# A change to a kernel

A Trainium2 kernel in raw Bass. Each change is traced through the code before it is run; then its result is given, and at the end why.

## The inputs

From the reference program:

~~~python
kernel_name = 'mk_gnn_resnorm_d1_gnn_r16_6e1e0a'
~~~

The reference program's inputs, by name, type and shape:

~~~text
x: float32 [3125, 128]
src: int32 [103125]
dst: int32 [103125]
L0_gnn_Wq1: float32 [128, 512]
L0_gnn_bq1: float32 [512]
L0_gnn_Wk1: float32 [128, 512]
L0_gnn_bk1: float32 [512]
L0_gnn_Wv1: float32 [128, 512]
L0_gnn_bv1: float32 [512]
L0_gnn_Ws1: float32 [128, 512]
L0_gnn_bs1: float32 [512]
L0_gnn_Wq2: float32 [512, 256]
L0_gnn_bq2: float32 [256]
L0_gnn_Wk2: float32 [512, 256]
L0_gnn_bk2: float32 [256]
L0_gnn_Wv2: float32 [512, 256]
L0_gnn_bv2: float32 [256]
L0_gnn_Ws2: float32 [512, 128]
L0_gnn_bs2: float32 [128]
~~~

## The kernel

This version passes the check below. Parts that the changes do not touch are left out, as marked.

~~~python
from contextlib import ExitStack
import concourse.bass as bass
import concourse.mybir as mybir
F32 = mybir.dt.float32
F16 = mybir.dt.float16
BF16 = mybir.dt.bfloat16
I32 = mybir.dt.int32
ALU = mybir.AluOpType
ACT = mybir.ActivationFunctionType
AX = mybir.AxisListType
RMAX = bass.bass_isa.ReduceOp.max
N = 3125
TP = 125
NT = N // TP
C = 128
H1, H2 = 4, 2
E = 103125
CE = 125
NCH = E // CE
CG = 11
CP = NCH // CG
PT = 4
PW = PT * TP
PIECES = [(a, min(a + PW, N)) for a in range(0, N, PW)]
NP = len(PIECES)
# ... lines 26 to 28 left out
SA = 5
SB = N // SA
NB = 2
WR = NB * TP
WD = WR // SA
NW = -(-N // (2 * WD)) * 2
# ... lines 35 to 38 left out
BIG = 2.0 ** 100
SCALE = float(C) ** -0.5
TINY = 1e-30
NO_EDGE = 1e28
# ... lines 43 to 48 stand in the diff
    if not (isinstance(value, int) and value <= 0):
        eng.wait_ge(sem, value)
def tiles_of(p):
    return range(PIECES[p][0] // TP, PIECES[p][1] // TP)
def build(nc, x, src, dst, Wq1, bq1, Wk1, bk1, Wv1, bv1, Ws1, bs1,
          Wq2, bq2, Wk2, bk2, Wv2, bv2, Ws2, bs2, out):
    mask_dram = nc.dram_tensor("mask_scratch", (NW * WD, N), F32, kind="Internal").ap()
    hT_dram = nc.dram_tensor("hT_scratch", (NT, C, H1 * TP), F32, kind="Internal").ap()
    with ExitStack() as ctx:
# ... lines 58 to 63 stand in the diff
                return lay.enter_context(nc.sbuf_tensor(name, shape, dt))
            layer1 = {
                "featT": sb1("xT", [C, NT, 1, TP]),
                "KT": sb1("KT1", [C, H1, 2, N], F16),
                "V": sb1("V1", [TP, NT, H1, 2, C], F16),
                "v_back": sb1("v_back1", [C, H1 * C]),
                "Wq": sb1("Wq1_sb", [C, 1, H1 * C]),
                "Ws": sb1("Ws1_sb", [C, 1, H1 * C]),
                "bq": sb1("bq1_sb", [C, H1]),
                "bs": sb1("bs1_sb", [TP, H1 * C]),
# ... lines 74 to 80 stand in the diff
            layer2 = {
                "featT": sb2("hT", [C, NT, H1, TP]),
                "KT": sb2("KT2", [C, H2, 2, N], F16),
                "V": sb2("V2", [TP, NT, H2, 2, C], F16),
                "v_back": sb2("v_back2", [C, H2 * C]),
                "Wq": sb2("Wq2_sb", [C, H1, H2 * C]),
                "Ws": sb2("Ws2_sb", [C, H1, C]),
                "bq": sb2("bq2_sb", [C, H2]),
# ... lines 89 to 95 stand in the diff
    def __init__(self, nc, sb, sem, layer, H, KC, W, v_row, bias_cols, v_back, abs_w, up, bank, ident):
        self.nc, self.H, self.KC, self.W = nc, H, KC, W
        self.v_row, self.cols = v_row, bias_cols
        self.v_back, self.abs_w, self.bank, self.ident = v_back, abs_w, bank, ident
        self.top = sb(f"feature_max{layer}", [C, KC])
        self.top_b = sb(f"feature_max_b{layer}", [C, KC, C])
        self.abs_rows = sb(f"bias_rows{layer}", [C, 3, H * C])
        self.up = up
        names = ("abs_weights", "feature_bounds", "bounds_summed", "ratio", "root", "scales", "scale_columns", "scaled")
        (self.s_abs, self.s_top, self.s_bound, self.s_ratio, self.s_root, self.s_up, self.s_colp, self.s_scaled) = (
            sem(f"{n}_ready{layer}") for n in names)
    def magnitudes(self, act):
        for i in range(3):
            act.activation(self.abs_w[:, i, :, :], self.W[i][:, :, :], ACT.Abs).then_inc(self.s_abs, 1)
            act.activation(self.abs_rows[:, i, :], self.v_row[:, :] if i == 2 else self.abs_rows[:, i, :], ACT.Abs).then_inc(self.s_abs, 1)
    def root(self, act):
        act.wait_ge(self.s_ratio, 1)
        act.activation(self.up[:, 0, :], self.up[:, 0, :], ACT.Sqrt).then_inc(self.s_root, 1)
    def bounds(self, pe):
        pe.wait_ge(self.s_abs, 6)
        pe.wait_ge(self.s_top, 1)
        for i in range(3):
            for k in range(self.KC):
                last = pe.matmul(self.bank[i][:, 0:self.H * C], self.top_b[:, k, :], self.abs_w[:, i, k, :],
                                 start=k == 0, stop=k == self.KC - 1)
            last.then_inc(self.s_bound, 1)
    def columns(self, pe):
        pe.wait_ge(self.s_up, 1)
# ... lines 124 to 151 stand in the diff
            dve.tensor_tensor(w[:, :, :], w[:, :, :], factor, ALU.mult).then_inc(self.s_scaled, 1)
        dve.tensor_tensor(self.v_row[:, :], self.v_row[:, :], up[:, 2, :], ALU.mult).then_inc(self.s_scaled, 1)
# ... lines 154 to 160 stand in the diff
                         ident, xres, L, mask_dram):
    xT, KT, V = L["featT"], L["KT"], L["V"]
    with ExitStack() as ctx:
        def sb(name, shape, dt=F32):
            return ctx.enter_context(nc.sbuf_tensor(name, shape, dt))
        def sem(name):
            return ctx.enter_context(nc.semaphore(name))
        Wk_sb, Wv_sb = sb("Wk1_sb", [C, 1, H1 * C]), sb("Wv1_sb", [C, 1, H1 * C])
        bk_sb, bv_sb = sb("bk1_sb", [C, H1]), sb("bv1_sb", [C, H1 * C])
        work = sb("work", [C, 5 * 512])
        abs_w = work[:, 0:3 * H1 * C].rearrange("c (i k n) -> c i k n", i=3, k=1)
        k_now = work[:, 3 * H1 * C:].rearrange("c (i n) -> c i n", i=2)
        v_now = sb("v_now", [TP, 2, H1, C])
# ... lines 174 to 180 stand in the diff
        base = sb("base", [CE, NW])
        hot = sb("hot", [C, RING * (WR + 2 * HB)], BF16)
        row_hot = hot[0:CE, 0:RING * WR].rearrange("e (r n) -> e r n", r=RING)
        col_hot = hot[0:CE, RING * WR:].rearrange("e (r n) -> e r n", r=RING)
        up = hot[:, 0:2 * 3 * H1 * C].bitcast(F32).rearrange("c (i n) -> c i n", i=3)
# ... lines 186 to 195 left out
        steps_i = sb("steps_i", [1, NW], I32)
        starts_f, offs_f = sb("starts_f", [1, NW]), sb("offs_f", [1, NW])
        table = sb("table", [1, 3, NW], I32)
# ... lines 199 to 205 stand in the diff
        s_ends = [sem("dst_loaded"), sem("src_loaded")]
        s_x, s_wk, s_bias, s_late = (sem(n) for n in ("x_loaded", "weights_loaded", "bias_loaded", "late_loaded"))
        s_ident0, s_ident, s_const = sem("ident_zeroed"), sem("ident_ready"), sem("const_ready")
        s_dve = sem("dve_chain")
        s_xtp, s_xt = sem("xT_in_psum"), sem("xT_ready")
        s_kp, s_k = sem("key_in_psum"), sem("key_ready")
        s_vp, s_v = sem("value_in_psum"), sem("value_ready")
        s_ep, s_e = sem("ends_in_psum"), sem("ends_ready")
        s_span, s_all = sem("span_ready"), sem("span_reduced")
        s_table = sem("table_ready")
        s_hot, s_hot_free = sem("hot_ready"), sem("hot_free")
        s_cnt = sem("count_in_psum")
        s_none, s_log, s_masked = sem("none_ready"), sem("logarithm_ready"), sem("mask_ready")
# ... lines 219 to 225 stand in the diff
            eng.dma_start(ends_i[:, which, :], dram.rearrange("(p n) -> p n", p=CP)).then_inc(s_ends[which], 16)
        XG = 4
        x_groups = [range(a, min(a + XG, NT)) for a in range(0, NT, XG)]
        EG = 6
        e_groups = [(w, g, min(g + EG, CG)) for w in range(2) for g in range(0, CG, EG)]
        KB, VB, EB = (0, 1), (2, 3), (0, 1)
        with nc.Block() as block:
            @block.sync
            def _(sp):
                ends_in(sp, 0, dst)
                sp.dma_start(xres[:, :, :], x.rearrange("(t p) c -> p t c", p=TP)).then_inc(s_x, 16)
                ends_in(sp, 1, src)
                blocks = mask_dram.rearrange("(w j) (a b) -> w (j a) b", j=TP // SA, a=SA)
                with sp.Fori(0, NW) as w:
                    for v in range(NB):
                        sp.wait_ge(s_masked, NB * w + v + 1)
                        for r0, r1 in ROW_SPLIT:
                            sp.dma_start(blocks[bass.ds(NB * w + v, 1), r0:r1, :].rearrange("w p b -> (w p) b"),
                                         log[r0:r1, v, 0:SB]).then_inc(s_stored[v], 16)
# ... lines 245 to 247 left out
            def _(act):
                act.dma_start(Wk_sb[:, 0, :], Wk).then_inc(s_wk, 16)
                act.dma_start(L["Wq"][:, 0, :], Wq).then_inc(s_wk, 16)
                act.dma_start(Wv_sb[:, 0, :], Wv).then_inc(s_wk, 16)
                for i, b in enumerate((bk, bq)):
                    act.dma_start(scales.abs_rows[:, i, :], b.partition_broadcast(C)).then_inc(s_rows, 16)
                act.dma_start(bv_sb[:, :], bv.partition_broadcast(C)).then_inc(s_rows, 16)
                with nc.allow_non_contiguous_dma("small bias columns"):
                    act.dma_start(bk_sb[:, :], bk.rearrange("(h c) -> c h", c=C)).then_inc(s_bias, 16)
                    act.dma_start(L["bq"][:, :], bq.rearrange("(h c) -> c h", c=C)).then_inc(s_bias, 16)
# ... lines 258 to 270 stand in the diff
                    h, (a, b) = n // NP, PIECES[n % NP]
                    act.wait_ge(s_kp, n + 1)
                    wait(act, s_klo, n - 1)
                    for to in (k_now[:, n % 2, 0:b - a], KT[:, h, 0, a:b]):
                        act.activation(to, bank[KB[n % 2]][:, 0:b - a], ACT.Identity, bias=bk_sb[:, h:h + 1]).then_inc(s_k, 1)
                act.wait_ge(s_late, 32)
                act.wait_ge(s_const, 5)
                with act.Fori(0, NW // 2) as i:
                    for u in range(2):
                        act.wait_ge(s_cnt, 2 * i + u + 1)
                        for v in range(NB):
                            n = 2 * i + u
                            act.wait_ge(s_stored[v], 16 * len(ROW_SPLIT) * n)
                            act.activation(none[:, v, :].rearrange("p (a b) -> p a b", a=2), counts(u, v), ACT.Relu,
                                           bias=big[:, 0:1], scale=-BIG).then_inc(s_none, 1)
# ... lines 286 to 288 left out
            def _(pool):
                pool.memset(ident[:, :], 0.0).then_inc(s_ident0, 1)
# ... lines 291 to 299 left out
                pool.memset(tiny[:, :], TINY).then_inc(s_const, 1)
                pool.memset(big[:, :], BIG).then_inc(s_const, 1)
                pool.iota(rows[:, :], [[1, WR]], base=0, channel_multiplier=0,
# ... lines 303 to 308 stand in the diff
                pool.wait_ge(s_bias, 48)
                pool.wait_ge(s_xtp, len(x_groups))
                pool.tensor_tensor(xres[:, :, :], xres[:, :, :],
                                   bs2_sb[:, :].unsqueeze(1).broadcast_to([TP, NT, C]), ALU.add).then_inc(s_const, 1)
# ... lines 313 to 320 stand in the diff
                        pool.tensor_tensor(log[:, v, :], log[:, v, :], none[:, v, :], ALU.subtract).then_inc(s_masked, 1)
            @block.vector
            def _(dve):
                chain = [0]
                def link(ins, sem=None):
                    chain[0] += sem is None
                    ins.then_inc(sem or s_dve, 1)
                    dve.wait_ge(sem or s_dve, chain[0] if sem is None else 1)
                dve.memset(zeros[:, :], 0.0).then_inc(s_hot_free, RING)
                dve.memset(row_of[:, NCH:NCH + KF], PAD)
                dve.memset(col_of[:, NCH:NCH + KF], PAD)
                dve.memset(zero_row[:, :], 0.0).then_inc(s_log, 2 * NB)
                for which in range(2):
                    dve.wait_ge(s_ends[which], 16)
                    link(dve.tensor_copy(ends_f[:, which, :], ends_i[:, which, :]))
                for n, (which, g0, g1) in enumerate(e_groups):
                    dve.wait_ge(s_ep, n + 1)
# ... lines 338 to 343 stand in the diff
                dve.wait_ge(s_const, 2)
                lo = dmin[:, :].unsqueeze(1).broadcast_to([CP, NW, CG])
                hi = dmax[:, :].unsqueeze(1).broadcast_to([CP, NW, CG])
                ids = chunk_id[:, :].unsqueeze(1).broadcast_to([CP, NW, CG])
                link(dve.tensor_tensor(below[:, :, :], lo, win[:, :, :], ALU.subtract))
                link(dve.tensor_scalar(below[:, :, :], below[:, :, :], float(WD), None, ALU.is_lt))
                link(dve.tensor_tensor(touch[:, :, :], hi, win[:, :, :], ALU.subtract))
                link(dve.scalar_tensor_tensor(touch[:, :, :], touch[:, :, :], 0.0, below[:, :, :], ALU.is_ge, ALU.mult))
                link(dve.scalar_tensor_tensor(below[:, :, :], ids, -float(NCH), touch[:, :, :], ALU.add, ALU.mult))
# ... lines 353 to 361 stand in the diff
                        dve.wait_ge(s_vp, n + 1)
                        wait(dve, s_vlo, n - 1)
                        dve.tensor_tensor(v_now[:, n % 2, :, :].rearrange("p h c -> p (h c)"), bank[VB[n % 2]][0:TP, :],
                                          bv_sb[0:TP, :], ALU.add).then_inc(s_v, 1)
# ... lines 366 to 379 stand in the diff
                link(dve.tensor_tensor(end_c[:, :], span_all[0:1, 1, :], first_c[:, :], ALU.subtract))
                dve.tensor_copy(first_i[:, :], first_c[:, :]).then_inc(s_table, 1)
                link(dve.tensor_reduce(most[:, :], end_c[:, :], AX.X, ALU.max))
                dve.tensor_scalar(few[:, :], most[:, :], float(KF), None, ALU.is_le).then_inc(s_table, 1)
                link(dve.tensor_scalar(end_c[:, :], end_c[:, :], 1.0, 1.0, ALU.max, ALU.add))
                link(dve.tensor_copy(steps_i[:, :], end_c[:, :]))
                link(dve.tensor_scalar(steps_i[:, :], steps_i[:, :], 1, None, ALU.arith_shift_right))
# ... lines 387 to 394 left out
                dve.wait_ge(s_cols, 2)
# ... lines 396 to 421 left out
            def _(pe):
                pe.wait_ge(s_ident, 1)
                for n, (which, g0, g1) in enumerate(e_groups):
                    pe.wait_ge(s_dve, 1 + which)
                    wait(pe, s_e, n - 1)
                    for g in range(g0, g1):
                        last = pe.transpose(bank[EB[n % 2]][0:CE, (g - g0) * CP:(g - g0 + 1) * CP],
                                            ends_f[:, which, g * CE:(g + 1) * CE], ident[0:CP, 0:CP])
                    last.then_inc(s_ep, 1)
                pe.wait_ge(s_x, 16)
                pe.wait_ge(s_e, len(e_groups))
                for n, g in enumerate(x_groups):
                    wait(pe, s_xt, n - 1)
                    for t in g:
                        last = pe.transpose(bank[EB[n % 2]][:, (t - g[0]) * TP:(t - g[0] + 1) * TP],
                                            xres[:, t, :], ident[0:TP, 0:TP])
                    last.then_inc(s_xtp, 1)
# ... lines 439 to 445 stand in the diff
                    wait(pe, s_k, 2 * (n - 1))
                    pe.matmul(bank[KB[n % 2]][:, 0:b - a], Wk_sb[:, 0, h * C:(h + 1) * C], xT_all[:, a:b],
                              start=True, stop=True).then_inc(s_kp, 1)
                    if n < NT:
                        wait(pe, s_v, n - 1)
                        pe.matmul(bank[VB[n % 2]][0:TP, :], xT[:, n, 0, :], Wv_sb[:, 0, :],
                                  start=True, stop=True).then_inc(s_vp, 1)
                pe.wait_ge(s_k, 2 * H1 * NP)
                pe.wait_ge(s_v, NT)
                pe.wait_ge(s_table, 5)
                def product(u, hot, first):
                    for v in range(NB):
                        for a in range(2):
                            ins = pe.matmul(counts(u, v)[:, a, :], row_hot[:, hot, v * TP:(v + 1) * TP],
                                            col_hot[:, hot, a * HB:(a + 1) * HB], start=first, stop=False,
                                            skip_group_check=True)
                    ins.then_inc(s_hot_free, 1)
                def add_zeros(u, width, first):
                    for v in range(NB):
                        for a in range(2):
                            ins = pe.matmul(counts(u, v)[:, a, 0:width], zeros[:, 0:TP], zeros[:, 0:width], start=first,
# ... lines 467 to 478 left out
                with pe.Else():
                    with pe.Fori(0, NW // 2) as i:
                        for u in range(2):
                            w = 2 * i + u
                            j0 = pe.value_load(table[0:1, 0, bass.ds(w, 1)], min_val=0, max_val=NCH * NW)
                            j1 = pe.value_load(table[0:1, 1, bass.ds(w, 1)], min_val=1, max_val=NCH * NW)
                            pe.wait_ge(s_log, NB * w + NB)
                            add_zeros(u, HB, True)
                            with pe.Fori(j0, j1) as j:
                                for hot in range(2):
# ... lines 489 to 495 stand in the diff
            return ctx.enter_context(nc.sbuf_tensor(name, shape, dt))
        def sem(name):
            return ctx.enter_context(nc.semaphore(name))
        Wk_sb, Wv_sb = sb("Wk2_sb", [C, H1, H2 * C]), sb("Wv2_sb", [C, H1, H2 * C])
        bk_sb, bv_sb = sb("bk2_sb", [C, H2]), sb("bv2_sb", [C, H2 * C])
# ... lines 501 to 507 stand in the diff
        s_vp, s_v = sem("value2_in_psum"), sem("value2_ready")
        s_klo, s_vhi, s_vlo = sem("key2_lo_ready"), sem("value2_hi_ready"), sem("value2_lo_ready")
        s_rows, s_dve = sem("bias2_rows_loaded"), sem("dve_chain2")
        scales = Scales(nc, sb, sem, 2, H2, H1, (Wk_sb, L["Wq"], Wv_sb), bv_sb,
                        (bk_sb, L["bq"]), L["v_back"], abs_w, up, bank, ident)
        with nc.Block() as block:
            @block.sync
            def _(sp):
                for p in range(NP):
                    t0, t1 = tiles_of(p)[0], tiles_of(p)[-1] + 1
                    sp.dma_start(hT[:, t0:t1, :, :].rearrange("c t h n -> c t (h n)"),
                                 hT_dram[t0:t1].rearrange("t c n -> c t n")).then_inc(s_h[p], 16)
            @block.scalar
            def _(act):
                act.dma_start(Wk_sb[:, :, :], Wk.rearrange("(k c) n -> c k n", c=C)).then_inc(s_w, 16)
                act.dma_start(L["Wq"][:, :, :], Wq.rearrange("(k c) n -> c k n", c=C)).then_inc(s_w, 16)
                act.dma_start(Wv_sb[:, :, :], Wv.rearrange("(k c) n -> c k n", c=C)).then_inc(s_w, 16)
                for i, b in enumerate((bk, bq)):
                    act.dma_start(scales.abs_rows[:, i, :], b.partition_broadcast(C)).then_inc(s_rows, 16)
                act.dma_start(bv_sb[:, :], bv.partition_broadcast(C)).then_inc(s_rows, 16)
                with nc.allow_non_contiguous_dma("small bias columns"):
                    act.dma_start(bk_sb[:, :], bk.rearrange("(h c) -> c h", c=C)).then_inc(s_bias, 16)
                    act.dma_start(L["bq"][:, :], bq.rearrange("(h c) -> c h", c=C)).then_inc(s_bias, 16)
                act.dma_start(L["Ws"][:, :, :], Ws.rearrange("(k c) n -> c k n", c=C)).then_inc(s_late, 16)
                act.wait_ge(s_w, 48)
                act.wait_ge(s_rows, 48)
                scales.magnitudes(act)
                scales.root(act)
                scales.wait_scaled(act)
                for n in range(H2 * NP):
                    h, (a, b) = n % H2, PIECES[n // H2]
                    act.wait_ge(s_kp, n + 1)
                    wait(act, s_klo, n - 1)
                    for to in (k_now[:, n % 2, 0:b - a], KT[:, h, 0, a:b]):
                        act.activation(to, bank[n % 2][:, 0:b - a], ACT.Identity, bias=bk_sb[:, h:h + 1]).then_inc(s_k, 1)
                act.wait_ge(s_late, 16)
            @block.gpsimd
            def _(pool):
# ... lines 546 to 553 stand in the diff
                def link(ins, sem=None):
# ... lines 555 to 564 stand in the diff
                        dve.wait_ge(s_k, 2 * n + 2)
                        dve.tensor_tensor(KT[:, h, 1, a:b], k_now[:, n % 2, 0:b - a], KT[:, h, 0, a:b],
                                          ALU.subtract).then_inc(s_klo, 1)
                        n += 1
                    for t in tiles_of(p):
                        dve.wait_ge(s_vp, t + 1)
# ... lines 571 to 581 stand in the diff
                    t0, t1 = tiles_of(p)[0], tiles_of(p)[-1] + 1
                    for h in range(H2):
                        wait(pe, s_k, 2 * (n - 1))
                        for k in range(H1):
                            last = pe.matmul(bank[n % 2][:, 0:b - a], Wk_sb[:, k, h * C:(h + 1) * C],
                                             hT[:, t0:t1, k, :], start=k == 0, stop=k == H1 - 1)
                        last.then_inc(s_kp, 1)
                        n += 1
                    for t in tiles_of(p):
                        wait(pe, s_v, t - 1)
                        for k in range(H1):
# ... lines 593 to 599 stand in the diff
        def sb(name, shape, dt=F32):
            return ctx.enter_context(nc.sbuf_tensor(f"{name}_l{layer}", shape, dt))
        def bank(name):
            return ctx.enter_context(nc.psum_tensor(f"{name}_l{layer}", [C, 512], F32))
        def sem(name):
            return ctx.enter_context(nc.semaphore(f"{name}_l{layer}"))
        q_now = sb("q_now", [C, 2, TP])
        QT = sb("QT", [C, 2, 2, TP], F16)
# ... lines 608 to 614 left out
        rowsT = sb("rowsT", [C, H * TP])
# ... lines 616 to 621 left out
        S = [bank(f"score{i}") for i in range(3)]
# ... lines 623 to 627 left out
        s_qp, s_qs, s_qh, s_q = (sem(n) for n in ("query_in_psum", "query_scaled", "query_hi_ready", "query_ready"))
        s_score, s_seen, s_masked = sem("score_ready"), sem("score_seen"), sem("score_masked")
        s_max, s_exp = sem("max_ready"), sem("exp_ready")
# ... lines 631 to 637 stand in the diff
        EP = len(EXP_PARTS)
        def over_tiles(eng, body):
            body(0, 0, 0)
            with eng.Fori(0, (NT - 3) // 2) as i:
# ... lines 642 to 645 left out
        def is_first(t):
            return isinstance(t, int) and t == 0
# ... lines 648 to 653 left out
        def score_bank_back(h, p):
            banks = [(q + g) % 3 for g in range(2) for q in range(NP)]
# ... lines 656 to 659 left out
        with nc.Block() as block:
            @block.sync
            def _(sp):
# ... lines 663 to 666 left out
                def store_rowsT(t):
                    sp.wait_ge(s_r, t + 1)
                    sp.dma_start(hT_dram[bass.ds(t, 1)].rearrange("a p n -> (a p) n"), rowsT[:, :]).then_inc(s_stored, 16)
# ... lines 670 to 681 left out
            def _(pool):
# ... lines 683 to 687 left out
                def tile(t, i, parity):
                    wait(pool, s_sp, t)
                    pool.tensor_copy(feat_now[:, :, :].rearrange("c k n -> c (k n)"),
                                     featT[:, bass.ds(t, 1), :, :].rearrange("c a k n -> c (a k n)")).then_inc(s_feat, 1)
                    for h in range(H):
# ... lines 693 to 697 left out
                        pool.tensor_tensor(o, o, v_back[0:TP, h * C:(h + 1) * C], ALU.mult).then_inc(s_back, 1)
                        pool.wait_ge(s_w2, s + 1)
                        pool.wait_ge(s_back, s + 1).then_inc(s_pool_seen, 1)
                        pool.tensor_scalar(o, o, weight[:, h % 2:h % 2 + 1], None, ALU.mult).then_inc(s_wtd, 1)
                        pool.wait_ge(s_skip, t + 1)
                        pool.wait_ge(s_wtd, s + 1)
                        if layer == 1:
                            if h == 0:
                                wait(pool, s_rp, t)
                            pool.tensor_tensor(rows[:, h * C:(h + 1) * C], o, skip[:, h * C:(h + 1) * C],
                                               ALU.add).then_inc(s_out, 1)
                        elif h == 0:
                            pool.tensor_tensor(rows[:, :], o, skip[:, :], ALU.add).then_inc(s_out, 1)
                        else:
                            pool.wait_ge(s_out, s)
                            pool.tensor_tensor(y[:, bass.ds(t, 1), :].rearrange("p a c -> p (a c)"), o, rows[:, :],
                                               ALU.add).then_inc(s_out, 1)
# ... lines 715 to 718 left out
            def _(act):
                def query(n, h):
                    act.wait_ge(s_qp, n + 1)
                    act.activation(q_now[:, h % 2, :], B_q[:, 0:TP], ACT.Identity, bias=bq_s[:, h:h + 1],
                                   scale=SCALE).then_inc(s_qs, 1)
# ... lines 724 to 729 stand in the diff
                        act.wait_ge(s_max, s + 1)
                    e = prob[:, h % 2, PIECES[EXP_PARTS[c][0]][0]:PIECES[EXP_PARTS[c][-1]][1]]
                    act.activation(e, e, ACT.Exp, bias=neg_max[:, h % 2:h % 2 + 1],
                                   accum_out=total[:, h % 2, c:c + 1]).then_inc(s_exp, 1)
                def high_part(s, h, p):
                    a, b = PIECES[p]
                    act.wait_ge(s_tp, NP * s + p + 1)
                    wait(act, s_pv, NP * (s - 1) + p + 1)
                    act.activation(probT[:, p, 0, 0:b - a], flip_bank(h, p)[0:TP, 0:b - a], ACT.Copy,
                                   scale=P_UP).then_inc(s_hi, 1)
# ... lines 740 to 755 left out
                act.mul(bq_s[:, :], bq[:, :], SCALE).then_inc(s_bq, 1)
# ... lines 757 to 767 left out
            def _(dve):
                def masked_scores(s, h, p, i, parity):
# ... lines 770 to 775 left out
                    dve.tensor_tensor_reduce(out=prob[:, h % 2, a:b], in0=score_bank(h, p)[0:TP, 0:b - a], in1=mask[:, parity, a:b],
                                             scale=1.0, scalar=-3.0e38, op0=ALU.add, op1=ALU.max,
                                             accum_out=piece_max[:, h % 2, p:p + 1]).then_inc(s_masked, 1)
                    if p == NP - 1:
                        dve.wait_ge(s_masked, NP * (s + 1))
                        wait(dve, s_w2, s - 1)
                        dve.tensor_reduce(neg_max[:, h % 2:h % 2 + 1], piece_max[:, h % 2, :], AX.X, ALU.max,
                                          negate=True).then_inc(s_max, 1)
                def low_part(s, h, p):
                    a, b = PIECES[p]
                    dve.wait_ge(s_hi, NP * s + p + 1)
                    dve.scalar_tensor_tensor(probT[:, p, 1, 0:b - a], flip_bank(h, p)[0:TP, 0:b - a], P_UP,
                                             probT[:, p, 0, 0:b - a], ALU.mult, ALU.subtract).then_inc(s_t, 1)
                def weights(s, h, k):
                    if k == 1:
                        dve.wait_ge(s_exp, EP * (s + 1))
                        dve.tensor_reduce(all_total[:, :], total[:, h % 2, :], AX.X, ALU.add).then_inc(s_tot, 1)
                    if k == 2:
                        dve.wait_ge(s_tot, s + 1)
                        dve.tensor_scalar(denom[:, :], all_total[:, :], 1.0 if layer == 1 else float(H2),
                                          EPS_DENOM, ALU.mult, ALU.add).then_inc(s_w0, 1)
                    if k == 3:
                        dve.wait_ge(s_w0, s + 1)
                        dve.reciprocal(inv[:, :], denom[:, :]).then_inc(s_w1, 1)
                    if k == 4:
                        dve.wait_ge(s_w1, s + 1)
                        wait(dve, s_wtd, s - 1)
                        dve.scalar_tensor_tensor(weight[:, h % 2:h % 2 + 1], neg_max[:, h % 2:h % 2 + 1], NO_EDGE, inv[:, :],
                                                 ALU.is_lt, ALU.mult).then_inc(s_w2, 1)
                def value_sum(s, h):
                    dve.wait_ge(s_pv, NP * (s + 1))
                    wait(dve, s_out, s - 1)
# ... lines 808 to 813 stand in the diff
                        for k in range(NP):
                            n, p = divmod(k + LEAD, NP)
                            tn, hn = ahead(t, h, n + 1)
                            if exists(tn):
                                on = (h + n + 1) // H
# ... lines 819 to 821 left out
                            n, p = divmod(k + 2, NP)
                            tn, hn = ahead(t, h, n)
                            if exists(tn):
                                low_part(s + n, hn, p)
                            weights(s, h, k)
                            if k == 4 and layer == 2 and h == 0 and not is_first(t):
# ... lines 828 to 833 stand in the diff
                                add = L["bs"][:, :] if layer == 1 else xres[:, bass.ds(t, 1), :].rearrange("p a c -> p (a c)")
                                dve.tensor_tensor(skip[:, :], B_skip[0:TP, 0:W], add, ALU.add).then_inc(s_skip, 1)
                for q in range(NP):
                    masked_scores(0, 0, q, 0, 0)
                for q in range(LEAD):
                    masked_scores(1, 1, q, 0, 0)
# ... lines 840 to 845 stand in the diff
            @block.tensor
            def _(pe):
                def query(n, t, h):
                    wait(pe, s_qs, n)
                    for k in range(KC):
                        last = pe.matmul(B_q[:, 0:TP], Wq[:, k, h * C:(h + 1) * C],
                                         featT[:, bass.ds(t, 1), k, :].rearrange("c a n -> c (a n)"),
                                         start=k == 0, stop=k == KC - 1)
                    last.then_inc(s_qp, 1)
                def scores(s, h, p):
# ... lines 856 to 858 left out
                    wait(pe, s_masked, NP * s + p + 1 - score_bank_back(h, p))
                    parts = ((0, 0), (0, 1), (1, 0))
                    for n, (i, j) in enumerate(parts):
                        last = pe.matmul(score_bank(h, p)[0:TP, 0:b - a], QT[:, h % 2, i, :], KT[:, h, j, a:b],
                                         start=n == 0, stop=n == len(parts) - 1)
                    last.then_inc(s_score, 1)
                def skip_product(t):
                    pe.wait_ge(s_feat, t + 1)
                    if layer == 1:
                        wait(pe, s_r, t)
                    else:
                        wait(pe, s_skip, t)
                    for k in range(KC):
                        last = pe.matmul(B_skip[0:TP, 0:W], feat_now[:, k, :], Ws[:, k, :], start=k == 0, stop=k == KC - 1)
                    last.then_inc(s_sp, 1)
                def rows_transposed(t):
                    pe.wait_ge(s_out, H * (t + 1))
                    for h in range(H):
                        last = pe.transpose(B_skip[:, h * TP:(h + 1) * TP], rows[:, h * C:(h + 1) * C], ident[0:TP, 0:TP])
                    last.then_inc(s_rp, 1)
                def transposes(s, p, h):
# ... lines 880 to 882 left out
                    for i, t in enumerate(tiles_of(p)):
                        last = pe.transpose(flip_bank(h, p)[0:TP, i * TP:(i + 1) * TP], prob[:, h % 2, t * TP:(t + 1) * TP],
                                            ident[0:TP, 0:TP])
                    last.then_inc(s_tp, 1)
                def values(s, p, h):
# ... lines 888 to 890 left out
                    for i, t in enumerate(tiles_of(p)):
# ... lines 892 to 894 left out
                        last = pe.matmul(O[0:TP, 0:C], lo, V[:, t, h, 0, :], start=False, stop=t == NT - 1,
# ... lines 896 to 975 left out
~~~

## The check

Each version is built for the chip and then run in the instruction-level simulator with its race detector on. The run must end, and the outputs must be finite and agree with the reference within bounds. A version can fail by a data race, a semaphore race, a deadlock, NaN or inf, wrong values, a read of memory that it has not written, or a refusal by the build. The simulator fills memory that was never written with NaN and refuses most reads of bytes that still belong to an earlier tile. The race detector takes semaphore waits and drains, with what follows from them, as order. Queue order serves between TensorE's matmuls and transposes, except in the row-tile case below; on another engine it does not order a compute instruction's write after an earlier compute instruction's read, whatever the distance. It also counts as data races, when nothing orders them, two engines on one PSUM bank and 32-partition quadrant, reads included; two matmuls from different row tiles of one tiling mode into one bank and quadrant; and two Pool instructions in which different Q7 cores both read or both write the same 16 partitions, the cores being counted from each operand's start partition. A wait on an engine's compute instruction covers its earlier compute instructions. Most reads of SBUF or PSUM bytes last written under another tensor's name are refused, padding included.

## Change 1, to the kernel above

~~~diff
--- before.py
+++ after.py
@@ -43,6 +43,7 @@
 P_UP = 2.0 ** 14
 V_UP = 2.0 ** 12
 EXPONENT = 0x7F800000
+INVERSE = 254 << 23
 EPS_DENOM = 1e-16
 EPS_NORM = 1e-5
 def wait(eng, sem, value):
@@ -58,6 +59,7 @@
         def sb(name, shape, dt=F32):
             return ctx.enter_context(nc.sbuf_tensor(name, shape, dt))
         ident = sb("ident", [C, C])
+        h_max = sb("h_max", [C, H1, NT, 1])
         xres = sb("xres", [TP, NT, C])
         with ExitStack() as lay:
             def sb1(name, shape, dt=F32):
@@ -74,7 +76,7 @@
             }
             mask_and_projections(nc, x, src, dst, Wk1, bk1, Wv1, bv1, Wq1, bq1, Ws1, bs1, bs2,
                                  ident, xres, layer1, mask_dram)
-            attention(nc, 1, H1, 1, layer1, mask_dram, ident, hT_dram=hT_dram)
+            attention(nc, 1, H1, 1, layer1, mask_dram, ident, hT_dram=hT_dram, h_max=h_max)
         with ExitStack() as lay:
             def sb2(name, shape, dt=F32):
                 return lay.enter_context(nc.sbuf_tensor(name, shape, dt))
@@ -89,7 +91,7 @@
             }
             y = sb2("y", [TP, NT, C])
             stats = sb2("stats", [TP, NT, 6])
-            projections2(nc, Wk2, bk2, Wv2, bv2, Wq2, bq2, Ws2, layer2, hT_dram, ident)
+            projections2(nc, Wk2, bk2, Wv2, bv2, Wq2, bq2, Ws2, layer2, hT_dram, h_max, ident)
             attention(nc, 2, H2, H1, layer2, mask_dram, ident, xres=xres, y=y, stats=stats)
             layer_norm(nc, y, stats, out)
 class Scales:
@@ -124,28 +126,33 @@
         for i in range(2):
             for h in range(self.H):
                 n = i * self.H + h
-                last = pe.matmul(self.bank[3][:, n:n + 1], self.up[0:1, i, h * C:(h + 1) * C], self.ident[0:1, 0:1],
+                last = pe.matmul(self.bank[4][:, n:n + 1], self.up[0:1, i, h * C:(h + 1) * C], self.ident[0:1, 0:1],
                                  start=True, stop=True)
         last.then_inc(self.s_colp, 1)
-    def scale(self, dve, link, features):
-        up, bound, H = self.up, self.abs_rows, self.H
+    def largest(self, dve, link, features):
         link(dve.tensor_reduce(self.top[:, :], features, AX.XY, ALU.max, apply_absolute_value=True))
         dve.tensor_copy(self.top_b[:, :, :], self.top[:, :].unsqueeze(2).broadcast_to([C, self.KC, C])
                         ).then_inc(self.s_top, 1)
+    def scale(self, dve, link):
+        up, bound, H = self.up, self.abs_rows, self.H
+        def power(to, of):
+            link(dve.tensor_scalar(to.bitcast(I32), of.bitcast(I32), EXPONENT, None, ALU.bitwise_and))
+        def inverse(to, of, sem=None):
+            link(dve.tensor_scalar(to.bitcast(I32), of.bitcast(I32), -1, INVERSE, ALU.mult, ALU.add), sem)
         for i in range(3):
             dve.wait_ge(self.s_bound, i + 1)
             ins = dve.scalar_tensor_tensor(bound[:, i, :], self.bank[i][:, 0:H * C], TINY, bound[:, i, :], ALU.max, ALU.add)
         link(ins)
-        link(dve.reciprocal(up[:, 0, :], bound[:, 0, :]))
+        power(up[:, 0, :], bound[:, 0, :])
+        inverse(up[:, 0, :], up[:, 0, :])
         dve.tensor_tensor(up[:, 0, :], bound[:, 1, :], up[:, 0, :], ALU.mult).then_inc(self.s_ratio, 1)
-        v_pow = self.v_back[:, :].bitcast(I32)
-        link(dve.tensor_scalar(v_pow, bound[:, 2, :].bitcast(I32), EXPONENT, None, ALU.bitwise_and))
-        link(dve.reciprocal(up[:, 2, :], self.v_back[:, :]))
+        power(self.v_back[:, :], bound[:, 2, :])
+        inverse(up[:, 2, :], self.v_back[:, :])
         dve.tensor_scalar(self.v_back[:, :], self.v_back[:, :], 1.0 / (V_UP * P_UP), None, ALU.mult)
         link(dve.tensor_scalar(up[:, 2, :], up[:, 2, :], V_UP, None, ALU.mult))
         dve.wait_ge(self.s_root, 1)
-        link(dve.tensor_scalar(up[:, 0, :].bitcast(I32), up[:, 0, :].bitcast(I32), EXPONENT, None, ALU.bitwise_and))
-        link(dve.reciprocal(up[:, 1, :], up[:, 0, :]), self.s_up)
+        power(up[:, 0, :], up[:, 0, :])
+        inverse(up[:, 1, :], up[:, 0, :], self.s_up)
         for i in range(3):
             w = self.W[i]
             factor = up[:, i, :].unsqueeze(1).broadcast_to([C, self.KC, H * C])
@@ -154,7 +161,9 @@
         dve.wait_ge(self.s_colp, 1)
         for i in range(2):
             b = self.cols[i]
-            dve.tensor_tensor(b[:, :], b[:, :], self.bank[3][:, i * H:(i + 1) * H], ALU.mult).then_inc(self.s_scaled, 1)
+            dve.tensor_tensor(b[:, :], b[:, :], self.bank[4][:, i * H:(i + 1) * H], ALU.mult).then_inc(self.s_scaled, 1)
+    def wait_weights(self, eng):
+        eng.wait_ge(self.s_scaled, 3)
     def wait_scaled(self, eng):
         eng.wait_ge(self.s_scaled, 6)
 def mask_and_projections(nc, x, src, dst, Wk, bk, Wv, bv, Wq, bq, Ws, bs, bs2,
@@ -174,7 +183,7 @@
         bs2_sb = sb("bs2_sb", [TP, C])
         ends_i = sb("ends_i", [CP, 2, CG * CE], I32)
         ends_f = ends_i[:, :, :].bitcast(F32)
-        digit = sb("digit", [CE, NCH])
+        digit, at_least = sb("digit", [CE, NCH]), sb("at_least", [CE, NCH])
         row_of, col_of = sb("row_of", [CE, NCH + KF]), sb("col_of", [CE, NCH + KF])
         dstE, srcE = row_of[:, 0:NCH], col_of[:, 0:NCH]
         rows, cols = sb("rows", [CE, WR], F16), sb("cols", [CE, 2 * HB], F16)
@@ -199,7 +208,7 @@
         first_i = sb("first_i", [1, NW], I32)
         most, few = sb("most", [1, 1]), sb("few", [1, 1], I32)
         banks = ctx.enter_context(nc.psum_tensor("mask_banks", [C, 8, 512], F32))
-        bank = [banks[:, i, :] for i in range(4)]
+        bank = [banks[:, i, :] for i in range(5)]
         def counts(u, v):
             i = 2 * NB * u + 2 * v
             return banks[0:TP, i:i + 2, 0:HB]
@@ -219,7 +228,7 @@
         s_stored = [sem("mask_stored_even"), sem("mask_stored_odd")]
         s_cols = sem("columns_ready")
         s_klo, s_vhi, s_vlo = sem("key_lo_ready"), sem("value_hi_ready"), sem("value_lo_ready")
-        s_rows = sem("bias_rows_loaded")
+        s_rows, s_digit = sem("bias_rows_loaded"), sem("digit_chain")
         scales = Scales(nc, sb, sem, 1, H1, 1, (Wk_sb, L["Wq"], Wv_sb), bv_sb,
                         (bk_sb, L["bq"]), L["v_back"], abs_w, up, bank, ident)
         def ends_in(eng, which, dram):
@@ -258,13 +267,13 @@
                 act.dma_start(bs2_sb[:, :], bs2.partition_broadcast(TP)).then_inc(s_bias, 16)
                 act.dma_start(L["bs"][:, :], bs.partition_broadcast(TP)).then_inc(s_late, 16)
                 act.dma_start(L["Ws"][:, 0, :], Ws).then_inc(s_late, 16)
-                act.wait_ge(s_wk, 48)
-                act.wait_ge(s_rows, 48)
-                scales.magnitudes(act)
                 for n, g in enumerate(x_groups):
                     act.wait_ge(s_xtp, n + 1)
                     act.copy(xT[:, g[0]:g[-1] + 1, 0, :].rearrange("c t n -> c (t n)"),
                              bank[EB[n % 2]][:, 0:len(g) * TP]).then_inc(s_xt, 1)
+                act.wait_ge(s_wk, 48)
+                act.wait_ge(s_rows, 48)
+                scales.magnitudes(act)
                 scales.root(act)
                 scales.wait_scaled(act)
                 for n in range(H1 * NP):
@@ -303,6 +312,20 @@
                           allow_small_or_imprecise_dtypes=True).then_inc(s_const, 1)
                 pool.iota(cols[:, :], [[1, 2 * HB]], base=0, channel_multiplier=0,
                           allow_small_or_imprecise_dtypes=True).then_inc(s_const, 1)
+                steps = [0]
+                def link(ins):
+                    steps[0] += 1
+                    ins.then_inc(s_digit, 1)
+                    pool.wait_ge(s_digit, steps[0])
+                pool.wait_ge(s_e, len(e_groups))
+                link(pool.tensor_scalar(digit[:, :], srcE, float(SB), None, ALU.is_ge))
+                for a in range(2, SA):
+                    link(pool.tensor_scalar(at_least[:, :], srcE, float(a * SB), None, ALU.is_ge))
+                    link(pool.tensor_tensor(digit[:, :], digit[:, :], at_least[:, :], ALU.add))
+                link(pool.tensor_scalar(dstE, dstE, float(SA), None, ALU.mult))
+                pool.tensor_tensor(dstE, dstE, digit[:, :], ALU.add).then_inc(s_cols, 1)
+                link(pool.tensor_scalar(at_least[:, :], digit[:, :], float(SB), None, ALU.mult))
+                pool.tensor_tensor(srcE, srcE, at_least[:, :], ALU.subtract).then_inc(s_cols, 1)
                 pool.wait_ge(s_span, 2)
                 pool.partition_all_reduce(span_all[:, :, :].rearrange("p a t -> p (a t)"),
                                           span[:, :, :].rearrange("p a t -> p (a t)"), CP, RMAX).then_inc(s_all, 1)
@@ -313,8 +336,6 @@
                 for t in range(NT):
                     pool.wait_ge(s_v, t + 1)
                     pool.tensor_copy(V[:, t, :, 0, :], v_now[:, t % 2, :, :]).then_inc(s_vhi, 1)
-                    pool.wait_ge(s_vhi, t + 1)
-                    pool.tensor_tensor(V[:, t, :, 1, :], v_now[:, t % 2, :, :], V[:, t, :, 0, :], ALU.subtract).then_inc(s_vlo, 1)
                 with pool.Fori(0, NW) as w:
                     for v in range(NB):
                         pool.wait_ge(s_log, NB * (w + 2) + v + 1)
@@ -338,6 +359,8 @@
                     to = (dstE, srcE)[which][:, :].rearrange("e (p g) -> e g p", g=CG)[:, g0:g1, :]
                     dve.tensor_copy(to, bank[EB[n % 2]][0:CE, 0:(g1 - g0) * CP].rearrange("e (g p) -> e g p", p=CP)
                                     ).then_inc(s_e, 1)
+                dve.wait_ge(s_xt, len(x_groups))
+                scales.largest(dve, link, xT[:, :, :, :].rearrange("c t k n -> c k t n"))
                 d = ends_f[:, 0, :].rearrange("p (g e) -> p g e", g=CG)
                 dve.tensor_reduce(dmin[:, :], d, AX.X, ALU.min)
                 link(dve.tensor_reduce(dmax[:, :], d, AX.X, ALU.max))
@@ -353,9 +376,8 @@
                 link(dve.tensor_reduce(span[:, 0, :], below[:, :, :], AX.X, ALU.min, negate=True))
                 link(dve.scalar_tensor_tensor(below[:, :, :], ids, 1.0, touch[:, :, :], ALU.add, ALU.mult))
                 dve.tensor_reduce(span[:, 1, :], below[:, :, :], AX.X, ALU.max).then_inc(s_span, 2)
-                dve.wait_ge(s_xt, len(x_groups))
                 dve.wait_ge(s_bias, 48)
-                scales.scale(dve, link, xT[:, :, :, :].rearrange("c t k n -> c k t n"))
+                scales.scale(dve, link)
                 for n in range(H1 * NP):
                     h, (a, b) = n // NP, PIECES[n % NP]
                     if n < NT:
@@ -366,14 +388,10 @@
                     dve.wait_ge(s_k, 2 * n + 2)
                     dve.tensor_tensor(KT[:, h, 1, a:b], k_now[:, n % 2, 0:b - a], KT[:, h, 0, a:b],
                                       ALU.subtract).then_inc(s_klo, 1)
-                dve.wait_ge(s_e, len(e_groups))
-                link(dve.tensor_scalar(digit[:, :], srcE[:, :], float(SB), None, ALU.is_ge))
-                for a in range(2, SA):
-                    link(dve.scalar_tensor_tensor(digit[:, :], srcE[:, :], float(a * SB), digit[:, :], ALU.is_ge, ALU.add))
-                dve.scalar_tensor_tensor(row_of[:, 0:NCH], dstE[:, :], float(SA), digit[:, :], ALU.mult, ALU.add
-                                         ).then_inc(s_cols, 1)
-                dve.scalar_tensor_tensor(col_of[:, 0:NCH], digit[:, :], -float(SB), srcE[:, :], ALU.mult, ALU.add
-                                         ).then_inc(s_cols, 1)
+                    if 1 <= n <= NT:
+                        t = n - 1
+                        dve.wait_ge(s_vhi, t + 1)
+                        dve.tensor_tensor(V[:, t, :, 1, :], v_now[:, t % 2, :, :], V[:, t, :, 0, :], ALU.subtract).then_inc(s_vlo, 1)
                 dve.wait_ge(s_all, 1)
                 link(dve.tensor_scalar(first_c[:, :], span_all[0:1, 0, :], -1.0, float(NCH), ALU.mult, ALU.add))
                 link(dve.tensor_scalar(first_c[:, :], first_c[:, :], float(NCH - 1), None, ALU.min))
@@ -439,7 +457,7 @@
                 pe.wait_ge(s_xt, len(x_groups))
                 scales.bounds(pe)
                 scales.columns(pe)
-                scales.wait_scaled(pe)
+                scales.wait_weights(pe)
                 xT_all = xT[:, :, 0, :].rearrange("c t n -> c (t n)")
                 for n in range(H1 * NP):
                     h, (a, b) = n // NP, PIECES[n % NP]
@@ -489,7 +507,7 @@
                                     pe.wait_ge(s_hot, 2 * j + hot + 1)
                                     product(u, hot, False)
                             add_zeros(u, 1, False).then_inc(s_cnt, 1)
-def projections2(nc, Wk, bk, Wv, bv, Wq, bq, Ws, L, hT_dram, ident):
+def projections2(nc, Wk, bk, Wv, bv, Wq, bq, Ws, L, hT_dram, h_max, ident):
     hT, KT, V = L["featT"], L["KT"], L["V"]
     with ExitStack() as ctx:
         def sb(name, shape, dt=F32):
@@ -501,7 +519,7 @@
         up = sb("scale_up2", [C, 3, H2 * C])
         abs_w = sb("abs_w2", [C, 3, H1, H2 * C])
         k_now, v_now = sb("k_now2", [C, 2, PW]), sb("v_now2", [TP, 2, H2, C])
-        bank = [ctx.enter_context(nc.psum_tensor(f"proj_bank{i}", [C, 512], F32)) for i in range(4)]
+        bank = [ctx.enter_context(nc.psum_tensor(f"proj_bank{i}", [C, 512], F32)) for i in range(5)]
         s_h = [sem(f"h_loaded{p}") for p in range(NP)]
         s_w, s_bias, s_late = sem("w2_loaded"), sem("bias2_loaded"), sem("late2_loaded")
         s_kp, s_k = sem("key2_in_psum"), sem("key2_ready")
@@ -546,8 +564,6 @@
                 for t in range(NT):
                     pool.wait_ge(s_v, t + 1)
                     pool.tensor_copy(V[:, t, :, 0, :], v_now[:, t % 2, :, :]).then_inc(s_vhi, 1)
-                    pool.wait_ge(s_vhi, t + 1)
-                    pool.tensor_tensor(V[:, t, :, 1, :], v_now[:, t % 2, :, :], V[:, t, :, 0, :], ALU.subtract).then_inc(s_vlo, 1)
             @block.vector
             def _(dve):
                 chain = [0]
@@ -555,10 +571,12 @@
                     chain[0] += sem is None
                     ins.then_inc(sem or s_dve, 1)
                     dve.wait_ge(sem or s_dve, chain[0] if sem is None else 1)
-                for p in range(NP):
-                    dve.wait_ge(s_h[p], 16)
+                scales.largest(dve, link, h_max[:, :, :, :])
                 dve.wait_ge(s_bias, 32)
-                scales.scale(dve, link, hT[:, :, :, :].rearrange("c t k n -> c k t n"))
+                scales.scale(dve, link)
+                def value_low(t):
+                    dve.wait_ge(s_vhi, t + 1)
+                    dve.tensor_tensor(V[:, t, :, 1, :], v_now[:, t % 2, :, :], V[:, t, :, 0, :], ALU.subtract).then_inc(s_vlo, 1)
                 n = 0
                 for p, (a, b) in enumerate(PIECES):
                     for h in range(H2):
@@ -571,11 +589,14 @@
                         wait(dve, s_vlo, t - 1)
                         dve.tensor_tensor(v_now[:, t % 2, :, :].rearrange("p h c -> p (h c)"),
                                           bank[2 + t % 2][0:TP, 0:H2 * C], bv_sb[0:TP, :], ALU.add).then_inc(s_v, 1)
+                        if t > 0:
+                            value_low(t - 1)
+                value_low(NT - 1)
             @block.tensor
             def _(pe):
                 scales.bounds(pe)
                 scales.columns(pe)
-                scales.wait_scaled(pe)
+                scales.wait_weights(pe)
                 n = 0
                 for p, (a, b) in enumerate(PIECES):
                     pe.wait_ge(s_h[p], 16)
@@ -593,7 +614,7 @@
                             last = pe.matmul(bank[2 + t % 2][0:TP, 0:H2 * C], hT[:, t, k, :], Wv_sb[:, k, :],
                                              start=k == 0, stop=k == H1 - 1)
                         last.then_inc(s_vp, 1)
-def attention(nc, layer, H, KC, L, mask_dram, ident, hT_dram=None, xres=None, y=None, stats=None):
+def attention(nc, layer, H, KC, L, mask_dram, ident, hT_dram=None, h_max=None, xres=None, y=None, stats=None):
     featT, KT, V, v_back, Wq, Ws, bq = (L[n] for n in ("featT", "KT", "V", "v_back", "Wq", "Ws", "bq"))
     W = H * C if layer == 1 else C
     with ExitStack() as ctx:
@@ -631,7 +652,7 @@
         s_tp, s_hi, s_t = sem("transposed_in_psum"), sem("probT_hi_ready"), sem("probT_ready")
         s_pv = sem("values_summed")
         s_sum, s_back, s_wtd, s_out = (sem(n) for n in ("sum_ready", "sum_scaled_back", "sum_weighted", "rows_ready"))
-        s_low, s_pool_seen = sem("sum_low_ready"), sem("pool_seen")
+        s_low, s_pool_seen, s_top = sem("sum_low_ready"), sem("pool_seen"), sem("largest_taken")
         s_sp, s_skip = sem("skip_in_psum"), sem("skip_ready")
         s_rp, s_r, s_stored = sem("rowsT_in_psum"), sem("rowsT_ready"), sem("rowsT_stored")
         s_tot, s_w0, s_w1, s_w2 = (sem(n) for n in ("total_ready", "denom_ready", "inverse_ready", "weight_ready"))
@@ -724,6 +745,7 @@
                 def rows_transposed(t):
                     act.wait_ge(s_rp, t + 1)
                     wait(act, s_stored, 16 * t)
+                    wait(act, s_top, t)
                     act.activation(rowsT[:, :], B_skip[:, 0:H * TP], ACT.Relu).then_inc(s_r, 1)
                 def exponentials(s, h, c):
                     if c == 0:
@@ -808,6 +830,10 @@
                     dve.tensor_copy(summed[:, h % 2, :], O[0:TP, C:2 * C]).then_inc(s_low, 1)
                     dve.wait_ge(s_low, s + 1)
                     dve.tensor_tensor(summed[:, h % 2, :], O[0:TP, 0:C], summed[:, h % 2, :], ALU.add).then_inc(s_sum, 1)
+                def largest_features(t):
+                    dve.wait_ge(s_r, t + 1)
+                    dve.tensor_reduce(h_max[:, :, bass.ds(t, 1), 0], rowsT[:, :].rearrange("c (k n) -> c k n", k=H),
+                                      AX.X, ALU.max).then_inc(s_top, 1)
                 def tile(t, i, parity):
                     for h in range(H):
                         s = t * H + h
@@ -828,6 +854,8 @@
                                 dve.wait_ge(s_out, s)
                                 dve.bn_stats(stats[:, bass.ds(t - 1, 1), :].rearrange("p a c -> p (a c)"),
                                              y[:, bass.ds(t - 1, 1), :].rearrange("p a c -> p (a c)"))
+                            if layer == 1 and k == 4 and h == 0 and not is_first(t):
+                                largest_features(t - 1)
                             if k == NP - 1 and h == 0:
                                 dve.wait_ge(s_sp, t + 1)
                                 wait(dve, s_out, s)
@@ -840,6 +868,8 @@
                 for q in range(2):
                     low_part(0, 0, q)
                 over_tiles(dve, tile)
+                if layer == 1:
+                    largest_features(NT - 1)
                 if layer == 2:
                     dve.wait_ge(s_out, H * NT)
                     dve.bn_stats(stats[:, NT - 1, :], y[:, NT - 1, :])
~~~

### Trace

1. The hunks in order.
   - Constant `INVERSE`.
   - New `h_max` [C, H1, NT, 1], passed to layer 1 attention and to `projections2`.
   - `Scales`: column products move from bank 3 to bank 4. `scale` splits into `largest` and `scale`. `power` and `inverse` replace the reciprocals. `wait_weights` is `s_scaled` ≥ 3.
   - Layer 1: new `at_least`, five entries in `bank`, new `s_digit`. ACT copies xT before `magnitudes`. Pool takes over the digit chain and `s_cols`, and drops the V low half. DVE runs `largest` earlier, drops the digits and gains V low. PE uses `wait_weights`.
   - Layer 2: five banks, V low on DVE, `largest` from `h_max`, the DVE `s_h` waits go, and PE uses `wait_weights`.
   - Attention: `s_top`, an ACT wait on it, and `largest_features` on DVE.

2. Is `inverse` exact? Its inputs are masked by `EXPONENT`, so each int32 is e·2^23. The Trainium skill's VectorE page computes integers in fp32, exact only below 2^24 in general. Here -e·2^23 + 254·2^23 = (254-e)·2^23, with a significand of at most 8 bits, so it is exact in fp32. The bits are the reciprocal of 2^(e-127). `TINY` keeps e well above 0. For row 0 the ratio now uses a rounded power, which changes only the choice of scale, and the later mask restores a power of two. `power` and `inverse` both go through `link`, so each read follows its write. Closed.

3. ACT and DVE start of layer 1. ACT copies each x group after `s_xtp`, and PE transposes x after `s_e`. DVE passes all `s_e`, then waits `s_xt` = 7 (25 tiles in groups of 4) and runs `largest`. PE waits `s_xt` and then `s_abs` ≥ 6, which ACT reaches after its copies. No cycle. The `s_dve` values 1 and 2 that PE waits for are still the two `ends_f` copies, since `largest` comes later.

4. Pool digits. `pool.wait_ge(s_e, len(e_groups))` covers the DVE writes of `dstE` and `srcE`. Each `link` waits for its count on `s_digit`: 1, then two per a in 2..4 up to 7, then 8 and 9. `at_least` is overwritten only after the linked add that read it. The `dstE` add follows the linked multiply, and the final subtract follows linked step 9. All operands are SBUF fp32 starting at partition 0, so each Q7 core meets its own partitions. DVE gets both results through `s_cols` ≥ 2. The formulas equal the removed ones: SA·dst + digit, and src - SB·digit.

5. Banks. `columns` now writes bank 4 of the mask banks, while V products use 2 and 3 and keys use 0 and 1. `counts(1, 0)` later covers banks 4 and 5. Can PE reach it while DVE still reads bank 4? PE first waits `s_k` ≥ 2·28 = 56. ACT only makes keys after `scales.wait_scaled(act)`, that is after all six `s_scaled` increments. Closed by that ACT wait. Layer 2 declares 5 of 8 banks.

6. V low on DVE, layer 1. At n=0 DVE writes `v_now[0]`; no low half. At n=1 it writes `v_now[1]`, then low(0) after `s_vhi` ≥ 1. At n=2 it waits `s_vlo` ≥ 1 before overwriting slot 0. At n=13 it waits for 12, supplied in iteration 12. At n=25 there is no V add and low(24) runs; n goes to 27, so all 25 are produced. Pool's read of a slot precedes `s_vhi`, hence `s_vlo`. Closed.

7. What did the old PE wait for six increments cover besides weights and bank 3? `scale` issues three weight multiplies (`s_scaled` 1 to 3), then `dve.tensor_tensor(self.v_row[:, :], ...)` (4), then two column multiplies (5, 6). For layer 1 `v_row` is `bv_sb`. Does anything make DVE wait for increment 4 before it reads `bv_sb`?
   - After `scale`, n=0 takes `if n < NT:` and then `dve.wait_ge(s_vp, n + 1)`, i.e. ≥ 1. `wait(dve, s_vlo, -1)` is nothing. Next comes the add of `bank[VB[0]]` and `bv_sb[0:TP, :]`.
   - `s_vp` = 1 comes from PE's first V product. Before it stand `scales.wait_weights(pe)` (≥ 3), a key matmul whose `wait(pe, s_k, -2)` is nothing, and `wait(pe, s_v, -1)`, also nothing.
   - So `s_vp` ≥ 1 proves the three weight multiplies and not the fourth DVE instruction. Previously PE's ≥ 6 carried that proof back to DVE.

8. Could another wait close it? `dve.wait_ge(self.s_colp, 1)` stands after the `v_row` multiply, but PE raises `s_colp` after `s_up` alone, which is before even the weight multiplies. The column multiplies only increment. The first `s_k` wait of DVE, which would inherit ACT's `wait_scaled`, stands after the n=0 V add. The hunk's line counts leave no unseen line between `scale` and that add.

9. Does DVE queue order serve? The check takes semaphore waits and drains as order, and grants queue order to TensorE only. The Trainium skill's VectorE page says the drain between operations does not make a same-engine read-after-write safe, and that a semaphore is needed. It also reports that one intervening DVE operation removed the stale read on the chip, and two column multiplies intervene here. That is a timing measurement rather than a wait, so the pair stays unordered for the detector. The code elsewhere guards such pairs with `link` or a wait, such as `s_low`.

10. Layer 2, same question. DVE handles both heads first: `dve.wait_ge(s_k, 2 * n + 2)` with n=0 needs ACT's key, after `wait_scaled`. The `bv_sb` read comes after it, so layer 2 is covered. The gap is in layer 1 only. V low there runs through low(24) by the final call.

11. Attention. `largest_features(t-1)` waits `s_r` ≥ t, reduces `rowsT` as [C, 4, 125] and writes [C, 4, 1] of `h_max`. ACT overwrites `rowsT` for t only after `s_top` ≥ t. Tiles 0 to 23 are taken in tiles 1 to 24 and tile 24 at the end, so `h_max` is fully written. Values follow Relu, so max equals absolute max. Could the DVE wait at k=4 deadlock? PE's and ACT's tile order is left out, so this cannot be fully closed; `skip_product(t)` already needs `s_r` ≥ t before DVE's k=6.

12. The fault met first is the layer 1 read of `bv_sb` by the first V add, unordered after the `v_row` multiply on every schedule of semaphores, because the reduced PE wait removed its only link. The possible deadlock of step 11 is unproved and later. The forecast is a data race on `bv_sb`; the remaining doubt is whether the detector lets the two intervening DVE instructions count.

Verdict before the run: it fails with a data race (chance of passing: 14 in 100).

### Result

The version failed with a data race.

~~~text
RaceCondition: Single-core race (core 0)
READ(bv1_sb) without proper synchronization with prior op WRITE(bv1_sb) which is DVE instruction #38, but this READ is only synchronized with DVE instructions through #37.
Prior Instruction I-453 : DVE TensorTensor out=[dt.float32@bv1_sb_set:[[512, 128], [1, 512]]] in=[dt.float32@bv1_sb_set:[[512, 128], [1, 512]], dt.float32@hot_set+1024:[[2190, 128], [1, 512]]] op=AluOpType.mult  update:S[scaled_ready1]++1
Current Instruction I-458 : DVE TensorTensor wait:S[value_in_psum]>=1 out=[dt.float32@v_now_set:[[1024, 125], [1, 512]]] in=[dt.float32@mask_banks_set+1024:[[4096, 125], [1, 512]], dt.float32@bv1_sb_set:[[512, 125], [1, 512]]] op=AluOpType.add  update:S[value_ready]++1
~~~

## Trying a fix

Step 7 found this: I-453 is its fourth `s_scaled` multiply, DVE #38, writing `bv1_sb`; I-458 is its n=0 V add, whose `value_in_psum` >= 1 wait proves DVE only through #37. DVE must wait for its own `s_scaled` count; PE keeps `wait_weights`, and step 10 covers layer 2.

~~~diff
--- before.py
+++ after.py
@@ -379,4 +379,5 @@
                 dve.wait_ge(s_bias, 48)
                 scales.scale(dve, link)
+                scales.wait_scaled(dve)
                 for n in range(H1 * NP):
                     h, (a, b) = n // NP, PIECES[n % NP]
~~~

Waiting for `s_scaled` >= 6 on DVE orders the `bv_sb` multiply before every layer 1 V add. All six increments come from DVE instructions already issued, so the wait cannot deadlock, and no increment is left uncounted. The early PE start stays. What remains is what the race hid: in attention, `largest_features` waits for `s_r` at k=4, and the order of PE and ACT there rests on left-out lines, so a deadlock is possible but less likely than a pass. Chance of passing: 75 in 100.

The patched version passed the check.

The run confirms that a wait on all six `s_scaled` increments removes the reported race and that the left-out tile order brings no deadlock; the patched version was not run on a chip. It cures the fault and keeps PE's start after three. The V add needs only the fourth increment; the wait for six also orders it after the two column multiplies. The forecast said openly that its deadlock doubt rested on left-out lines.

## Why change 1 failed

By the check's rule, order on DVE must come from a wait or a drain and what follows from them; DVE's own queue does not order a read after its earlier write. Before the change, PE's `scales.wait_scaled(pe)` stood ahead of its first V product, so `s_vp` protected the V add indirectly. On a chip, two column multiplies stand between, so harm is unclear and was not run.

The trace in hindsight. The forecast was right, and by the real cause. Step 7 decided it, step 8 closed the other waits and step 9 gave the rule.

The result settles the doubt left in step 12: the two intervening DVE instructions do not count as order. Step 11 rested partly on left-out lines for the tile order of PE and ACT. Its possible deadlock is settled for this check by the patched version, which keeps `largest_features` and the `s_top` wait unchanged and passes.

To carry over. When a consumer's semaphore threshold is lowered so that it can start early, list every access the old count covered, and check whether any engine, the producing one included, relied on that consumer's signal to order a later access after one of them.
